# Per-slot expert MLP with residual, layer norm and pairwise rotation

A Trainium2 kernel in raw Bass, and a series of changes to it. Each change is traced through the code, then its result is given.

The kernel sorts the batch slots by expert, builds index tables on chip, then runs one slot per pipeline step: two matrix products with a GELU between them, a residual, a layer norm and a rotation. Activations and weights are split into scaled fp16 high and low parts, and the tensor engine sums three partial products in PSUM. SP transposes `x16` into `xT16` and `h16` into `hT16` by DMA; the scalar engine computes square sums, GELU and high parts; the vector engine computes scales, low parts, residual, norm and rotation. The pool engine streams and splits the next rank's weights into the other of two buffers. Counting semaphores order everything, together with the program order of each engine, in which one wait often covers several hazards.

## The inputs

The reference program's inputs, by name, type and shape:

~~~text
x: float32 [128, 128, 512]
itok_B_0_7: int32 [128]
condB_theta: float32 [128]
condB_phi: float32 [128]
L0_cond_Wi: float32 [8, 512, 2048]
L0_cond_bi: float32 [8, 2048]
L0_cond_Wo: float32 [8, 2048, 512]
L0_cond_bo: float32 [8, 512]
L0_cond_gamma: float32 [8, 512]
L0_cond_beta: float32 [8, 512]
~~~

## The kernel

This version passes the check below.

~~~python
import concourse.bass as bass
from concourse import mybir
from contextlib import ExitStack
F32 = mybir.dt.float32
F16 = mybir.dt.float16
I32 = mybir.dt.int32
ALU = mybir.AluOpType
ACT = mybir.ActivationFunctionType
AX = mybir.AxisListType
ADD_LANES = bass.bass_isa.ReduceOp.add
P = 128
BANK = 512
LN_EPS = 1e-12
EXP1 = 1 << 23
EXP2 = 1 << 24
SCALE, INVERSE, BOUND = 204, 50, 65
SCALE_F, INVERSE_F = 268, -14
TWO_PI_PARTS = (6.28125, 0.0019350051879882812, 3.0199159819567e-07)
TO_INTEGER = 1.5 * 2.0 ** 23
BELOW_PI = 3.1415925
class Steps:
    def __init__(self, engine, sem):
        self.engine, self.sem, self.n = engine, sem, 0
    def step(self, ins):
        ins.then_inc(self.sem, 1)
        self.n += 1
        self.engine.wait_ge(self.sem, self.n)
    def clear(self):
        self.engine.sem_clear(self.sem)
        self.n = 0
def expert_mlp_rotate_kernel(nc, x, itok, theta, phi, Wi, bi, Wo, bo, gamma, beta, out):
    S, T, H = x.shape
    E, _, I = Wi.shape
    KH, KI = H // P, I // P
    NB = I // BANK
    GC = KI // NB
    Q = 4
    QN = H * I // P // Q
    XB = 6
    HB = 2
    WO_SPLIT = 2
    assert T == P and S == P and H == BANK and E % 2 == 0 and NB == Q == KH
    ctx = ExitStack()
    with ctx:
        def sb(name, shape, dt=F32):
            return ctx.enter_context(nc.sbuf_tensor(name, shape, dt))
        def pb(name, shape, dt=F32):
            return ctx.enter_context(nc.psum_tensor(name, shape, dt))
        def sem(name):
            return ctx.enter_context(nc.semaphore(name))
        wi16 = sb("wi16", [P, 2, 2, KH, I], F16)
        wo16 = sb("wo16", [P, 2, 2, KI, H], F16)
        staged = sb("staged", [P, 2, QN])
        bi_all = sb("bi_all", [P, 2, I])
        bgb_all = sb("bgb_all", [P, 2, 3, H])
        hid = sb("hid", [P, I])
        h16 = sb("h16", [P, HB, 2, BANK], F16)
        hT16 = sb("hT16", [P, NB, 2, GC, P], F16)
        xbuf = sb("xbuf", [P, XB, H])
        x16 = sb("x16", [P, 2, H], F16)
        xT16 = sb("xT16", [P, 2, 2, KH, P], F16)
        y = sb("y", [P, H])
        turned = sb("turned", [P, H])
        rot = sb("rot", [P, S, 8])
        tab = sb("tab", [1, 3 * S + 2 * E + 1], I32)
        BATCH, RANK, BUF, EXPERT, BEFORE = 0, S, 2 * S, 3 * S, 3 * S + E
        tok = sb("tok", [P, 7])
        SS, SX, ZS, TM, TB = (tok[:, j:j + 1] for j in range(5))
        HSCALE = [tok[:, j:j + 1] for j in (5, 6)]
        inv = sb("inv", [P, XB, 2])
        ISX, ISH = range(2)
        ex = sb("ex", [P, 2, 4])
        IWI, AWI, NBI, IWO = range(4)
        wscale = sb("wscale", [P, 2])
        ln = sb("ln", [P, 16])
        consts = sb("consts", [P, 6], I32)
        pool_s = sb("pool_s", [P, 4])
        boot_ss = sb("boot_ss", [P, 2 * Q + 2])
        z_ps = pb("z_ps", [P, NB, BANK])
        o_ps = pb("o_ps", [P, 2, BANK])
        sq_ps = pb("sq_ps", [P, BANK])
        boot_ps = pb("boot_ps", [P, BANK])
        keys_i = hid[:, 0:129].bitcast(I32)
        iota_i = hid[:, 132:261].bitcast(I32)
        keys_e = hid[:, 264:393]
        keys_k = hid[:, 396:525]
        iota_f = hid[:, 528:657]
        less = hid[:, 660:788]
        onehot = hid[:, 792:920]
        onehot_r = hid[:, 924:924 + E]
        after_r = hid[:, 940:940 + E + 1]
        ones = hid[:, 960:961]
        cols = hid[:, 964:980]
        angle = hid[:, 980:1010]
        spread = hid[:, 1024:1024 + 4 * P]
        s_idx = sem("s_idx")
        s_angin = sem("s_angin")
        s_iota = sem("s_iota")
        s_pool = sem("s_pool")
        s_dve = sem("s_dve")
        s_act = sem("s_act")
        s_ang = sem("s_ang")
        s_sin = sem("s_sin")
        s_less = sem("s_less")
        s_rankp = sem("s_rankp")
        s_onehot = sem("s_onehot")
        s_tabp = sem("s_tabp")
        s_tables = sem("s_tables")
        s_braw = [sem(f"s_braw{i}") for i in range(2 * Q)]
        s_bsq = sem("s_bsq")
        s_bsqp = sem("s_bsqp")
        s_bsum = sem("s_bsum")
        s_bscale = sem("s_bscale")
        s_bhi = sem("s_bhi")
        s_blo = sem("s_blo")
        s_bpool = sem("s_bpool")
        s_bias = [sem(f"s_bias{i}") for i in range(2)]
        s_bgb = [sem(f"s_bgb{i}") for i in range(2)]
        s_bbias = sem("s_bbias")
        s_stage = [sem(f"s_stage{i}") for i in range(2)]
        s_wi = sem("s_wi")
        s_wo = sem("s_wo")
        s_x = [sem(f"s_x{i}") for i in range(2)]
        s_y = sem("s_y")
        s_sq = sem("s_sq")
        s_sx = sem("s_sx")
        s_xT = sem("s_xT")
        s_xhi = sem("s_xhi")
        s_xlo = sem("s_xlo")
        s_g1 = sem("s_g1")
        s_z = sem("s_z")
        s_gelu = sem("s_gelu")
        s_hT = [sem(f"s_hT{i}") for i in range(NB)]
        s_hhi = sem("s_hhi")
        s_hlo = [sem(f"s_hlo{i}") for i in range(NB)]
        s_g2 = sem("s_g2")
        s_res = sem("s_res")
        s_ln = sem("s_ln")
        s_done = sem("s_done")
        block = ctx.enter_context(nc.Block())
        def slot_value(engine, table, s, top, least=0):
            return engine.value_load(tab[0:1, bass.ds(s + table, 1)], min_val=least, max_val=top)
        def pipeline(engine, iteration):
            iteration(1, 1)
            iteration(2, 0)
            with engine.Fori(1, (S - 4) // 2) as i:
                iteration(i * 2 + 1, 1, True)
                iteration(i * 2 + 2, 0, True)
            for s in range(S - 3, S + 2):
                iteration(s, s % 2)
        def there(s, d, inner):
            return inner or 0 <= s + d < S
        def wi_quarter(e, q):
            return Wi[bass.ds(e, 1), q * P:(q + 1) * P, :].rearrange("e p n -> p (e n)")
        def wo_quarter(e, q):
            rows = slice(q * GC * P, (q + 1) * GC * P)
            return Wo[bass.ds(e, 1), rows, :].rearrange("e (c p) n -> p (e c) n", p=P)
        def by_rows(region):
            return region.rearrange("p (c n) -> p c n", n=H)
        def load_bi(queue, e, b, landed):
            queue.dma_start(bi_all[:, b, :], bi[bass.ds(e, 1), :].broadcast_to([P, I])).then_inc(landed, 16)
        def load_bgb(queue, e, b, landed):
            for j, v in enumerate((bo, gamma, beta)):
                queue.dma_start(bgb_all[:, b, j, :], v[bass.ds(e, 1), :].broadcast_to([P, H])).then_inc(landed, 16)
        @block.sync
        def _(sp):
            sp.dma_start(keys_i[:, 0:S], itok.partition_broadcast(P)).then_inc(s_idx, 16)
            sp.dma_start(keys_i[:, S:S + 1], itok.rearrange("(p o) -> p o", o=1)).then_inc(s_idx, 16)
            sp.dma_start(angle[:, 0:1], theta.rearrange("(p o) -> p o", o=1)).then_inc(s_angin, 16)
            sp.dma_start(angle[:, 1:2], phi.rearrange("(p o) -> p o", o=1)).then_inc(s_angin, 16)
            sp.wait_ge(s_tables, 1)
            e0 = slot_value(sp, EXPERT, 0, E - 1)
            raw = wi16[:, 1].rearrange("p a k n -> p (a k n)").bitcast(F32)
            for q in range(Q):
                sp.dma_start(raw[:, q * QN:(q + 1) * QN], wi_quarter(e0, q)).then_inc(s_braw[q], 16)
            load_bi(sp, e0, 0, s_bbias)
            load_bgb(sp, e0, 0, s_bbias)
            def transpose_x(k):
                sp.wait_ge(s_xlo, 1)
                sp.sem_clear(s_xlo)
                sp.dma_start_transpose(xT16[:, k].rearrange("p a k t -> p (a k) t"),
                                       x16[:].rearrange("p a n -> p (a n)")).then_inc(s_xT, 16)
            def transpose_h(n):
                sp.wait_ge(s_hlo[n], 1)
                sp.sem_clear(s_hlo[n])
                sp.dma_start_transpose(hT16[:, n].rearrange("p a c t -> p (a c) t"),
                                       h16[:, n % HB].rearrange("p a t -> p (a t)")).then_inc(s_hT[n], 16)
            def iteration(s, k, inner=False):
                if there(s, -1, inner):
                    transpose_h(NB - 1)
                if there(s, 1, inner):
                    transpose_x(1 - k)
                if there(s, 0, inner):
                    for n in range(NB - 1):
                        transpose_h(n)
            iteration(-1, 1)
            iteration(0, 0)
            pipeline(sp, iteration)
        @block.gpsimd
        def _(pool):
            g = nc.gpsimd
            chain = Steps(pool, s_pool)
            g.iota(iota_i[:, 0:S], [[1, S]], base=0, channel_multiplier=0)
            g.iota(iota_i[:, S:S + 1], [[1, 1]], base=0, channel_multiplier=1)
            for j, c in enumerate((EXP2, EXP1, SCALE * EXP1, INVERSE * EXP1, (INVERSE + 30) * EXP1,
                                   BOUND * EXP1)):
                last = g.memset(consts[:, j:j + 1], c)
            last.then_inc(s_iota, 1)
            def scale_of(ss, scale_out, outs, chain):
                c = consts
                chain.step(g.tensor_tensor(pool_s[:, 1:2].bitcast(I32), ss.bitcast(I32), c[:, 0:1], ALU.divide))
                chain.step(g.tensor_tensor(pool_s[:, 2:3].bitcast(I32), pool_s[:, 1:2].bitcast(I32), c[:, 1:2], ALU.mult))
                t = pool_s[:, 2:3].bitcast(I32)
                if scale_out is not None:
                    chain.step(g.tensor_tensor(scale_out.bitcast(I32), c[:, 2:3], t, ALU.subtract))
                for o, j in outs:
                    chain.step(g.tensor_tensor(o.bitcast(I32), t, c[:, j:j + 1], ALU.add))
            def scales(what, ss, b, chain):
                col = lambda k: ex[:, b, k:k + 1]
                if what == "wi":
                    scale_of(ss, wscale[:, 0:1], [(col(IWI), 3), (col(AWI), 4)], chain)
                elif what == "wo":
                    scale_of(ss, wscale[:, 1:2], [(col(IWO), 3)], chain)
                else:
                    scale_of(ss, None, [(col(NBI), 5)], chain)
            def boot_matrix(m):
                pool.wait_ge(s_bsum, m + 1)
                chain.step(g.partition_all_reduce(pool_s[:, 0:1], boot_ss[:, 2 * Q + m:2 * Q + m + 1], P, ADD_LANES))
                scales(("wi", "wo")[m], pool_s[:, 0:1], 0, chain)
                g.engine_nop().then_inc(s_bscale, 1)
            def boot_bias():
                pool.wait_ge(s_bbias, 64)
                for n in range(NB):
                    piece = bi_all[:, 0, n * BANK:(n + 1) * BANK]
                    chain.step(g.tensor_tensor((y if n else turned)[:], piece, piece, ALU.mult))
                    if n:
                        chain.step(g.tensor_tensor(turned[:], turned[:], y[:], ALU.add))
                w = BANK // 2
                while w:
                    chain.step(g.tensor_tensor(turned[:, 0:w], turned[:, 0:w], turned[:, w:2 * w], ALU.add))
                    w //= 2
                scales("bi", turned[:, 0:1], 0, chain)
                g.engine_nop().then_inc(s_bscale, 1)
            PIECE = 512
            def fold(acc):
                w = QN // 2
                while w:
                    chain.step(g.tensor_tensor(acc[:, 0:w], acc[:, 0:w], acc[:, w:2 * w], ALU.add))
                    w //= 2
                return acc[:, 0:1]
            def split(hi, lo, raw, scale):
                chain.step(g.tensor_scalar(hi, raw, scale, 1.0, ALU.mult, ALU.mult))
                chain.step(g.tensor_scalar(raw, raw, scale, 1.0, ALU.mult, ALU.mult))
                chain.step(g.tensor_tensor(lo, raw, hi, ALU.subtract))
            flat = lambda w, b: w[:, b].rearrange("p a k n -> p (a k n)")
            acc0 = flat(wo16, 0).bitcast(F32)[:, Q * QN // 2:Q * QN // 2 + QN]
            first_raw = flat(wi16, 1).bitcast(F32)[:, 0:QN]
            pool.wait_ge(s_braw[0], 16)
            chain.step(g.tensor_tensor(acc0, first_raw, first_raw, ALU.mult))
            chain.step(g.tensor_copy(boot_ss[:, 0:1], fold(acc0)))
            g.engine_nop().then_inc(s_bsqp, 1)
            boot_matrix(0)
            boot_bias()
            boot_matrix(1)
            for q in range(WO_SPLIT, Q):
                pool.wait_ge(s_braw[Q + q], 16)
                for at in range(q * QN, (q + 1) * QN, PIECE):
                    p = slice(at, at + PIECE)
                    split(flat(wo16, 0)[:, p], flat(wo16, 0)[:, Q * QN + at:Q * QN + at + PIECE],
                          flat(wo16, 1).bitcast(F32)[:, p], wscale[:, 1:2])
                g.engine_nop().then_inc(s_bpool, 1)
            pool.wait_ge(s_blo, Q + WO_SPLIT)
            g.engine_nop().then_inc(s_wo, 1)
            def rank(r, b):
                chain.clear()
                boot = r == 1
                e = slot_value(pool, EXPERT, r, E - 1)
                before = None if boot else slot_value(pool, BEFORE, r - 1, S, 1)
                def stage(j):
                    m, q = j // (2 * Q), j % Q
                    to = staged[:, j % 2, :]
                    if m == 0:
                        pool.dma_start(to, wi_quarter(e, q)).then_inc(s_stage[j % 2], 16)
                    else:
                        pool.dma_start(by_rows(to), wo_quarter(e, q)).then_inc(s_stage[j % 2], 16)
                def quarter(j):
                    pool.wait_ge(s_stage[j % 2], ((r - 1) * 2 * Q + j // 2 + 1) * 16)
                    return staged[:, j % 2, :]
                def used(j):
                    if j + 2 < 4 * Q:
                        stage(j + 2)
                stage(0)
                stage(1)
                j = 0
                for m, w in enumerate((wi16, wo16)):
                    hi = w[:, b, 0].rearrange("p k n -> p (k n)")
                    lo = w[:, b, 1].rearrange("p k n -> p (k n)")
                    room = lo.bitcast(F32)
                    acc, sq = room[:, 0:QN], room[:, QN:2 * QN]
                    for q in range(Q):
                        raw = quarter(j)
                        if j == 0 and not boot:
                            pool.wait_ge(s_res, before)
                        if j == 2 * Q and not boot:
                            pool.wait_ge(s_ln, before)
                        for at in range(0, QN, PIECE):
                            p = slice(at, at + PIECE)
                            to = (acc if q == 0 else sq)[:, p]
                            chain.step(g.tensor_tensor(to, raw[:, p], raw[:, p], ALU.mult))
                            if q:
                                chain.step(g.tensor_tensor(acc[:, p], acc[:, p], sq[:, p], ALU.add))
                        used(j)
                        if j == 0:
                            load_bi(pool, e, b, s_bias[b])
                        if j == 2 * Q:
                            load_bgb(pool, e, b, s_bgb[b])
                        j += 1
                    fold(acc)
                    chain.step(g.partition_all_reduce(pool_s[:, 0:1], acc[:, 0:1], P, ADD_LANES))
                    scales(("wi", "wo")[m], pool_s[:, 0:1], b, chain)
                    if m == 0:
                        pool.wait_ge(s_bias[b], (r + 1) // 2 * 16)
                        chain.step(g.tensor_tensor(acc, bi_all[:, b, :], bi_all[:, b, :], ALU.mult))
                        fold(acc)
                        scales("bi", acc[:, 0:1], b, chain)
                    for q in range(Q):
                        raw = quarter(j)
                        for at in range(0, QN, PIECE):
                            p, o = slice(at, at + PIECE), slice(q * QN + at, q * QN + at + PIECE)
                            split(hi[:, o], lo[:, o], raw[:, p], wscale[:, m:m + 1])
                        used(j)
                        j += 1
                    if m == 1:
                        pool.wait_ge(s_bgb[b], (r + 1) // 2 * 48)
                    g.engine_nop().then_inc((s_wi, s_wo)[m], 1)
            for r in range(1, E):
                rank(r, r % 2)
        @block.scalar
        def _(act):
            a = nc.scalar
            chain = Steps(act, s_act)
            def load_x(s, k, b):
                act.dma_start(xbuf[:, bass.ds(s % XB, 1), :].rearrange("p a n -> p (a n)"),
                              x[bass.ds(b, 1), :, :].rearrange("a t n -> t (a n)")).then_inc(s_x[k], 16)
            def x_of(s):
                return xbuf[:, bass.ds(s % XB, 1), :].rearrange("p a n -> p (a n)")
            def fetch_x(s, k):
                b = slot_value(act, BATCH, s, S - 1)
                if not isinstance(s, int) or s >= XB:
                    act.wait_ge(s_done, s - XB + 1)
                load_x(s, k, b)
            def sum_x(s, k):
                act.wait_ge(s_x[k], 16)
                act.sem_clear(s_x[k])
                a.activation(sq_ps[:], x_of(s), ACT.Square, accum_out=SS).then_inc(s_sq, 1)
            def hi_x(s):
                act.wait_ge(s_sx, 1)
                act.sem_clear(s_sx)
                a.activation(x16[:, 0, :], x_of(s), ACT.Copy, scale=SX).then_inc(s_xhi, 1)
            def gelu_bank(s, k, n):
                hb = hid[:, n * BANK:(n + 1) * BANK]
                act.wait_ge(s_z, s * NB + n + 1)
                a.activation(hb, hb, ACT.Gelu).then_inc(s_gelu, 1)
                act.wait_ge(s_gelu, s * NB + n + 1)
                if n >= HB:
                    act.wait_ge(s_hT[n - HB], (s + 1) * 16)
                elif not isinstance(s, int) or s >= 1:
                    act.wait_ge(s_hT[n - HB + NB], s * 16)
                a.activation(h16[:, n % HB, 0, :], hb, ACT.Copy, scale=HSCALE[k]).then_inc(s_hhi, 1)
            def store(s):
                b = slot_value(act, BATCH, s, S - 1)
                act.wait_ge(s_done, s + 1)
                act.dma_start(out[bass.ds(b, 1), :, :].rearrange("a t n -> t (a n)"), y[:]).then_inc(s_y, 16)
            def iteration(s, k, inner=False):
                ahead, here = there(s, 1, inner), there(s, 0, inner)
                if there(s, 2, inner):
                    fetch_x(s + 2, k)
                if ahead:
                    sum_x(s + 1, 1 - k)
                if here:
                    gelu_bank(s, k, 0)
                if ahead:
                    hi_x(s + 1)
                if here:
                    for n in range(1, NB):
                        gelu_bank(s, k, n)
                if there(s, -2, inner):
                    store(s - 2)
            raws = [w[:, 1].rearrange("p a k n -> p (a k n)").bitcast(F32) for w in (wi16, wo16)]
            his = [w[:, 0, 0].rearrange("p k n -> p (k n)") for w in (wi16, wo16)]
            drop = his[1].bitcast(F32)[:, 0:QN]
            def squares(m, q):
                act.wait_ge(s_braw[m * Q + q], 16)
                n = m * Q + q
                chain.step(a.activation(drop, raws[m][:, q * QN:(q + 1) * QN], ACT.Square,
                                        accum_out=boot_ss[:, n:n + 1]))
                a.nop().then_inc(s_bsq, 1)
            def hi_parts(m):
                act.wait_ge(s_bscale, (1, 3)[m])
                for q in range((Q, WO_SPLIT)[m]):
                    c = slice(q * QN, (q + 1) * QN)
                    a.activation(his[m][:, c], raws[m][:, c], ACT.Copy,
                                 scale=wscale[:, m:m + 1]).then_inc(s_bhi, 1)
            act.wait_ge(s_tables, 1)
            load_x(0, 0, slot_value(act, BATCH, 0, S - 1))
            act.wait_ge(s_tables, 2)
            e0 = slot_value(act, EXPERT, 0, E - 1)
            fetch_x(1, 1)
            sum_x(0, 0)
            squares(0, 1)
            hi_x(0)
            squares(0, 2)
            squares(0, 3)
            for q in range(Q):
                act.dma_start(by_rows(raws[1][:, q * QN:(q + 1) * QN]),
                              wo_quarter(e0, q)).then_inc(s_braw[Q + q], 16)
            act.wait_ge(s_ang, 1)
            a.activation(angle[:, 20:24], angle[:, 16:20], ACT.Sin).then_inc(s_sin, 1)
            hi_parts(0)
            for q in range(Q):
                squares(1, q)
            iteration(0, 0)
            hi_parts(1)
            pipeline(act, iteration)
            act.wait_ge(s_y, 16 * S)
        @block.vector
        def _(dve):
            v = nc.vector
            chain = Steps(dve, s_dve)
            step = chain.step
            step(v.memset(ones, 1.0))
            dve.wait_ge(s_idx, 32)
            dve.wait_ge(s_iota, 1)
            step(v.tensor_copy(keys_e, keys_i))
            step(v.tensor_copy(iota_f, iota_i))
            step(v.tensor_scalar(keys_k, keys_e, 0.0, float(E), ALU.is_lt, ALU.mult))
            step(v.tensor_tensor(keys_e, keys_e, keys_k, ALU.add))
            step(v.tensor_scalar(keys_e, keys_e, 0.0, E - 1.0, ALU.max, ALU.min))
            step(v.scalar_tensor_tensor(out=keys_k, in0=keys_e, scalar=float(S), in1=iota_f, op0=ALU.mult, op1=ALU.add))
            least = cols[0:1, 5:7].bitcast(I32)
            step(v.tensor_reduce(cols[0:1, 5:6], keys_k[0:1, 0:S], AX.X, ALU.min))
            step(v.tensor_copy(least[:, 1:2], cols[0:1, 5:6]))
            step(v.tensor_scalar(tab[0:1, EXPERT:EXPERT + 1], least[:, 1:2], S.bit_length() - 1, None, ALU.logical_shift_right))
            v.tensor_scalar(tab[0:1, BATCH:BATCH + 1], least[:, 1:2], S - 1, None, ALU.bitwise_and).then_inc(s_tables, 1)
            pos, start, first, rank, fe = (cols[:, j:j + 1] for j in range(5))
            e_col, k_col, i_col = keys_e[:, S:S + 1], keys_k[:, S:S + 1], iota_f[:, S:S + 1]
            step(v.tensor_scalar(less, keys_k[:, 0:S], k_col, None, ALU.is_lt))
            step(v.reduce_sum(pos, less, AX.X))
            step(v.tensor_scalar(less, keys_e[:, 0:S], e_col, None, ALU.is_lt))
            step(v.reduce_sum(start, less, AX.X))
            step(v.tensor_tensor(first, pos, start, ALU.is_equal))
            step(v.tensor_tensor(fe, first, e_col, ALU.mult))
            step(v.tensor_scalar(onehot, iota_f[:, 0:S], pos, None, ALU.is_equal))
            v.tensor_scalar(less, keys_e[:, 0:S], e_col, None, ALU.is_gt).then_inc(s_less, 1)
            dve.wait_ge(s_rankp, 1)
            step(v.tensor_copy(rank, boot_ps[:, 0:1]))
            step(v.tensor_scalar(onehot_r, iota_f[:, 0:E], rank, None, ALU.is_equal))
            step(v.tensor_scalar(after_r, iota_f[:, 0:E + 1], rank, None, ALU.is_gt))
            v.engine_nop().then_inc(s_onehot, 1)
            dve.wait_ge(s_tabp, 1)
            v.tensor_copy(tab[0:1, BATCH + 1:BATCH + S], boot_ps[0:1, 1:S])
            v.tensor_copy(tab[0:1, EXPERT + 1:EXPERT + E], boot_ps[0:1, 2 * S + 1:2 * S + E])
            v.tensor_copy(tab[0:1, BEFORE:BEFORE + E + 1], boot_ps[0:1, 3 * S:3 * S + E + 1])
            step(v.tensor_copy(tab[0:1, RANK:RANK + S], boot_ps[0:1, S:2 * S]))
            step(v.tensor_scalar(tab[0:1, BUF:BUF + S], tab[0:1, RANK:RANK + S], 1, None, ALU.bitwise_and))
            v.engine_nop().then_inc(s_tables, 1)
            def row(tile, b, cols=slice(None)):
                cols = cols if isinstance(cols, tuple) else (cols,)
                return tile[(slice(None), bass.ds(b, 1), *cols)].rearrange("p a n -> p (a n)")
            def as_int(ap):
                return ap.bitcast(I32)
            def scale_x(s):
                dve.wait_ge(s_sq, s + 1)
                if not isinstance(s, int) or s >= 1:
                    dve.wait_ge(s_xhi, s)
                step(v.tensor_scalar(as_int(TM), as_int(SS), 24, None, ALU.logical_shift_right))
                step(v.tensor_scalar(as_int(row(inv, s % XB, slice(ISX, ISX + 1))), as_int(TM),
                                     float(EXP1), float(INVERSE * EXP1), ALU.mult, ALU.add))
                step(v.tensor_scalar(as_int(SX), as_int(TM), float(-EXP1), float(SCALE * EXP1),
                                     ALU.mult, ALU.add))
                v.engine_nop().then_inc(s_sx, 1)
            def scale_h(s, k, b):
                isx = row(inv, s % XB, slice(ISX, ISX + 1))
                ish = row(inv, s % XB, slice(ISH, ISH + 1))
                of = lambda k: row(ex, b, slice(k, k + 1))
                step(v.tensor_scalar(TB, isx, of(AWI), of(NBI), ALU.mult, ALU.add))
                step(v.tensor_scalar(as_int(TM), as_int(TB), 23, None, ALU.logical_shift_right))
                step(v.tensor_scalar(as_int(HSCALE[k]), as_int(TM), float(-EXP1), float(SCALE_F * EXP1), ALU.mult, ALU.add))
                step(v.tensor_scalar(as_int(ish), as_int(TM), float(EXP1), float(INVERSE_F * EXP1), ALU.mult, ALU.add))
                step(v.tensor_scalar(ZS, isx, of(IWI), None, ALU.mult))
            def z_bank(s, n, b):
                dve.wait_ge(s_g1, s * NB + n + 1)
                hb = slice(n * BANK, (n + 1) * BANK)
                v.scalar_tensor_tensor(out=hid[:, hb], in0=z_ps[:, n, :], scalar=ZS,
                                       in1=row(bi_all, b, hb), op0=ALU.mult, op1=ALU.add).then_inc(s_z, 1)
            def lo_x(s):
                dve.wait_ge(s_xhi, s + 1)
                v.scalar_tensor_tensor(out=x16[:, 1, :], in0=row(xbuf, s % XB), scalar=SX, in1=x16[:, 0, :],
                                       op0=ALU.mult, op1=ALU.subtract).then_inc(s_xlo, 1)
            def lo_group(s, k, n):
                hb = slice(n * BANK, (n + 1) * BANK)
                dve.wait_ge(s_hhi, s * NB + n + 1)
                v.scalar_tensor_tensor(out=h16[:, n % HB, 1, :], in0=hid[:, hb], scalar=HSCALE[k], in1=h16[:, n % HB, 0, :],
                                       op0=ALU.mult, op1=ALU.subtract).then_inc(s_hlo[n], 1)
            os, mean, var, t, rstd = ln[:, 0:1], ln[:, 1:2], ln[:, 2:3], ln[:, 3:4], ln[:, 4:5]
            def residual(s, k, b):
                dve.wait_ge(s_g2, s + 1)
                step(v.tensor_scalar(os, row(inv, s % XB, slice(ISH, ISH + 1)), row(ex, b, slice(IWO, IWO + 1)), None, ALU.mult))
                xr = row(xbuf, s % XB)
                v.scalar_tensor_tensor(out=xr, in0=o_ps[:, k, :], scalar=os, in1=xr, op0=ALU.mult, op1=ALU.add).then_inc(s_res, 1)
            def moments(s, b):
                xr = row(xbuf, s % XB)
                dve.wait_ge(s_res, s + 1)
                step(v.tensor_tensor(xr, xr, row(bgb_all, b, (0, slice(None))), ALU.add))
                step(v.bn_stats(ln[:, 8:14], xr))
                step(v.bn_aggr(ln[:, 1:3], ln[:, 8:14]))
                step(v.tensor_scalar(var, var, LN_EPS, None, ALU.add))
            def root():
                step(v.tensor_scalar(as_int(t), as_int(var), 1, None, ALU.logical_shift_right))
                step(v.tensor_scalar(as_int(rstd), as_int(t), -1.0, float(0x5F3759DF), ALU.mult, ALU.add))
                for _ in range(3):
                    step(v.tensor_scalar(t, rstd, rstd, var, ALU.mult, ALU.mult))
                    step(v.tensor_scalar(t, t, -0.5, 1.5, ALU.mult, ALU.add))
                    step(v.tensor_scalar(rstd, rstd, t, None, ALU.mult))
            def normalise(s, b):
                xr = row(xbuf, s % XB)
                step(v.scalar_tensor_tensor(out=xr, in0=xr, scalar=mean, in1=row(bgb_all, b, (1, slice(None))), op0=ALU.subtract, op1=ALU.mult))
                v.scalar_tensor_tensor(out=xr, in0=xr, scalar=rstd, in1=row(bgb_all, b, (2, slice(None))), op0=ALU.mult, op1=ALU.add).then_inc(s_ln, 1)
            quads = lambda ap: ap.rearrange("p (d f) -> p d f", f=4)
            pairs = lambda ap: ap.rearrange("p (d f) -> p d f", f=2)
            def rotate_products(s, inner):
                table = lambda k: rot[:, bass.ds(s, 1), k:k + 4].to_broadcast([P, H // 4, 4])
                xr = row(xbuf, s % XB)
                dve.wait_ge(s_ln, s + 1)
                step(v.tensor_tensor(quads(turned[:]), quads(xr), table(4), ALU.mult))
                if inner or s >= 1:
                    dve.wait_ge(s_y, s * 16)
                step(v.tensor_tensor(quads(y[:]), quads(xr), table(0), ALU.mult))
            def rotate_sums():
                step(v.tensor_tensor(pairs(y[:])[:, :, 0], pairs(y[:])[:, :, 0], pairs(turned[:])[:, :, 1], ALU.add))
                v.tensor_tensor(pairs(y[:])[:, :, 1], pairs(y[:])[:, :, 1], pairs(turned[:])[:, :, 0], ALU.add).then_inc(s_done, 1)
            def iteration(s, k, inner=False):
                chain.clear()
                ahead, here = there(s, 1, inner), there(s, 0, inner)
                back, last = there(s, -1, inner), there(s, -2, inner)
                b = r = b2 = None
                if here and not inner and s == 0:
                    b, r = 0, 0
                elif here:
                    b, r = slot_value(dve, BUF, s, 1), slot_value(dve, RANK, s, E - 1)
                if last:
                    b2 = slot_value(dve, BUF, s - 2, 1)
                    residual(s - 2, k, b2)
                if here:
                    dve.wait_ge(s_wi, r + 1)
                    scale_h(s, k, b)
                if last:
                    moments(s - 2, b2)
                if here:
                    z_bank(s, 0, b)
                if ahead:
                    scale_x(s + 1)
                if back:
                    lo_group(s - 1, 1 - k, NB - 1)
                if last:
                    root()
                    normalise(s - 2, b2)
                if here:
                    z_bank(s, 1, b)
                if ahead:
                    lo_x(s + 1)
                if here:
                    lo_group(s, k, 0)
                if last:
                    rotate_products(s - 2, inner)
                if here:
                    z_bank(s, 2, b)
                    lo_group(s, k, 1)
                if last:
                    rotate_sums()
                if here:
                    z_bank(s, 3, b)
                    lo_group(s, k, 2)
            raws = [w[:, 1].rearrange("p a k n -> p (a k n)").bitcast(F32) for w in (wi16, wo16)]
            his = [w[:, 0, 0].rearrange("p k n -> p (k n)") for w in (wi16, wo16)]
            los = [w[:, 0, 1].rearrange("p k n -> p (k n)") for w in (wi16, wo16)]
            def total(m):
                dve.wait_ge(s_bsq, (Q - 1, 2 * Q - 1)[m])
                if m == 0:
                    dve.wait_ge(s_bsqp, 1)
                step(v.reduce_sum(boot_ss[:, 2 * Q + m:2 * Q + m + 1], boot_ss[:, m * Q:(m + 1) * Q], AX.X))
                v.engine_nop().then_inc(s_bsum, 1)
            def lo_parts(m):
                for q in range((Q, WO_SPLIT)[m]):
                    c = slice(q * QN, (q + 1) * QN)
                    dve.wait_ge(s_bhi, m * Q + q + 1)
                    v.scalar_tensor_tensor(out=los[m][:, c], in0=raws[m][:, c], scalar=wscale[:, m:m + 1],
                                           in1=his[m][:, c], op0=ALU.mult, op1=ALU.subtract).then_inc(s_blo, 1)
                dve.wait_ge(s_blo, (Q, Q + WO_SPLIT)[m])
            scale_x(0)
            lo_x(0)
            dve.wait_ge(s_angin, 32)
            turns, r = angle[:, 4:6], angle[:, 8:10]
            step(v.tensor_scalar(turns, angle[:, 0:2], 1.0 / 6.283185307179586, TO_INTEGER, ALU.mult, ALU.add))
            step(v.tensor_scalar(turns, turns, -TO_INTEGER, None, ALU.add))
            step(v.tensor_copy(r, angle[:, 0:2]))
            for part in TWO_PI_PARTS:
                step(v.scalar_tensor_tensor(out=r, in0=turns, scalar=-part, in1=r, op0=ALU.mult, op1=ALU.add))
            step(v.tensor_scalar(angle[:, 18:20], r, BELOW_PI, -BELOW_PI, ALU.min, ALU.max))
            step(v.scalar_tensor_tensor(out=r, in0=angle[:, 18:20], scalar=-1.0, in1=angle[:, 18:20],
                                        op0=ALU.mult, op1=ALU.max))
            v.tensor_scalar(angle[:, 16:18], r, -1.0, 1.5707963267948966, ALU.mult, ALU.add).then_inc(s_ang, 1)
            total(0)
            dve.wait_ge(s_sin, 1)
            for j in range(4):
                step(v.tensor_copy(spread[:, j * P:(j + 1) * P], angle[:, 20 + j:21 + j].to_broadcast([P, P])))
            v.engine_nop().then_inc(s_onehot, 1)
            lo_parts(0)
            v.engine_nop().then_inc(s_wi, 1)
            dve.wait_ge(s_tabp, 2)
            for col, src, sign in ((0, 0, 1), (1, 0, 1), (2, 1, 1), (3, 1, 1), (4, 2, -1), (5, 2, 1), (6, 3, -1), (7, 3, 1)):
                step(v.tensor_scalar(rot[:, :, col], o_ps[:, 0, src * S:(src + 1) * S], float(sign), None, ALU.mult))
            total(1)
            dve.wait_ge(s_bscale, 2)
            iteration(0, 0)
            lo_parts(1)
            pipeline(dve, iteration)
        @block.tensor
        def _(pe):
            t = nc.tensor
            fe, first, rank = cols[:, 4:5], cols[:, 2:3], cols[:, 3:4]
            pe.wait_ge(s_less, 1)
            t.matmul(boot_ps[:, 0:1], less, first, start=True, stop=True).then_inc(s_rankp, 1)
            pe.wait_ge(s_onehot, 1)
            t.matmul(boot_ps[0:1, 0:S], iota_f[:, S:S + 1], onehot, start=True, stop=True)
            t.matmul(boot_ps[0:1, S:2 * S], rank, onehot, start=True, stop=True)
            t.matmul(boot_ps[0:1, 2 * S:2 * S + E], fe, onehot_r, start=True, stop=True)
            t.matmul(boot_ps[0:1, 3 * S:3 * S + E + 1], ones, after_r, start=True, stop=True).then_inc(s_tabp, 1)
            pe.wait_ge(s_tables, 2)
            PASSES = ((1, 0), (0, 1), (0, 0))
            def first_product_by_quarters():
                for k in range(KH):
                    pe.wait_ge(s_blo, k + 1)
                    for n in range(NB):
                        cs = slice(n * BANK, (n + 1) * BANK)
                        for a, w in PASSES:
                            last = t.matmul(z_ps[:, n, :], xT16[:, 0, a, k, :], wi16[:, 0, w, k, cs],
                                            start=(k == 0 and (a, w) == PASSES[0]),
                                            stop=(k == KH - 1 and (a, w) == PASSES[-1]))
                        if k == KH - 1:
                            last.then_inc(s_g1, 1)
            def first_product(s, j, n, b):
                pe.wait_ge(s_z, (s - 1) * NB + n + 1)
                cs = slice(n * BANK, (n + 1) * BANK)
                for k in range(KH):
                    for a, w in PASSES:
                        last = t.matmul(z_ps[:, n, :], xT16[:, j, a, k, :], wi16[:, bass.ds(b, 1), w, k, cs],
                                        start=(k == 0 and (a, w) == PASSES[0]),
                                        stop=(k == KH - 1 and (a, w) == PASSES[-1]))
                last.then_inc(s_g1, 1)
            def wait_boot_wo(q):
                if q < WO_SPLIT:
                    pe.wait_ge(s_blo, Q + q + 1)
                else:
                    pe.wait_ge(s_bpool, q - WO_SPLIT + 1)
            def second_product(s, j, n, b):
                pe.wait_ge(s_hT[n], (s + 1) * 16)
                for c in range(GC):
                    for a, w in PASSES:
                        last = t.matmul(o_ps[:, j, :], hT16[:, n, a, c, :], wo16[:, bass.ds(b, 1), w, n * GC + c, :],
                                        start=(n == 0 and c == 0 and (a, w) == PASSES[0]),
                                        stop=(n == NB - 1 and c == GC - 1 and (a, w) == PASSES[-1]))
                if n == NB - 1:
                    last.then_inc(s_g2, 1)
            def iteration(s, k, inner=False):
                back, here = there(s, -1, inner), there(s, 0, inner)
                boot = not inner and s == 1
                b = b1 = r1 = None
                if back:
                    b1 = slot_value(pe, BUF, s - 1, 1)
                    if not boot:
                        r1 = slot_value(pe, RANK, s - 1, E - 1)
                if here:
                    b, r = slot_value(pe, BUF, s, 1), slot_value(pe, RANK, s, E - 1)
                    pe.wait_ge(s_xT, (s + 1) * 16)
                    pe.wait_ge(s_wi, r + 1)
                for n in range(NB):
                    if here:
                        first_product(s, k, n, b)
                    if boot:
                        wait_boot_wo(n)
                    elif back and n == 0:
                        pe.wait_ge(s_wo, r1 + 1)
                        if inner or s >= 3:
                            pe.wait_ge(s_res, s - 2)
                    if back:
                        second_product(s - 1, 1 - k, n, b1)
            pe.wait_ge(s_onehot, 2)
            for j in range(4):
                last = t.matmul(o_ps[:, 0, j * S:(j + 1) * S], spread[:, j * P:(j + 1) * P], onehot, start=True, stop=True)
            last.then_inc(s_tabp, 1)
            pe.wait_ge(s_xT, 16)
            first_product_by_quarters()
            pipeline(pe, iteration)
_INS = ["x", "itok_B_0_7", "condB_theta", "condB_phi", "L0_cond_Wi", "L0_cond_bi", "L0_cond_Wo",
        "L0_cond_bo", "L0_cond_gamma", "L0_cond_beta"]
def kernel(**inputs):
    import numpy as np
    import concourse.bacc as bacc
    from concourse import mybir as mb
    from concourse.bass_utils import run_bass_kernel_spmd
    nc = bacc.Bacc("TRN2", target_bir_lowering=False, num_devices=1,
                   dynamic_dma_scratch_size=1024)
    arrays, args = {}, []
    for name in _INS:
        a = np.ascontiguousarray(inputs[name])
        arrays[f"in_{name}"] = a
        args.append(nc.dram_tensor(f"in_{name}", a.shape, mb.dt.from_np(a.dtype), kind="ExternalInput").ap())
    shape = arrays["in_x"].shape
    args.append(nc.dram_tensor("out", shape, mb.dt.float32, kind="ExternalOutput").ap())
    expert_mlp_rotate_kernel(nc, *args)
    result = run_bass_kernel_spmd(nc, [arrays], core_ids=[0])
    return result.results[0]["out"]
~~~

## The check

Each version is built for the chip and then run in the instruction-level simulator with its race detector on. The run must end, and the outputs must be finite and agree with the reference within bounds. A version can fail by a data race (a PSUM bank conflict among them), a semaphore race, a deadlock, NaN or inf, wrong values, a read of memory that it has not written, or a refusal by the build. The simulator fills memory that was never written with NaN and refuses most reads of bytes that still belong to an earlier tile.

## Change 1, to the kernel above

~~~diff
--- before.py
+++ after.py
@@ -186,10 +186,10 @@
                 sp.dma_start_transpose(hT16[:, n].rearrange("p a c t -> p (a c) t"),
                                        h16[:, n % HB].rearrange("p a t -> p (a t)")).then_inc(s_hT[n], 16)
             def iteration(s, k, inner=False):
+                if there(s, 1, inner):
+                    transpose_x(1 - k)
                 if there(s, -1, inner):
                     transpose_h(NB - 1)
-                if there(s, 1, inner):
-                    transpose_x(1 - k)
                 if there(s, 0, inner):
                     for n in range(NB - 1):
                         transpose_h(n)
@@ -357,8 +357,10 @@
                 act.wait_ge(s_sx, 1)
                 act.sem_clear(s_sx)
                 a.activation(x16[:, 0, :], x_of(s), ACT.Copy, scale=SX).then_inc(s_xhi, 1)
-            def gelu_bank(s, k, n):
+            def gelu_bank(s, k, n, ahead):
                 hb = hid[:, n * BANK:(n + 1) * BANK]
+                if ahead and n == NB - 1:
+                    act.wait_ge(s_xT, (s + 2) * 16)
                 act.wait_ge(s_z, s * NB + n + 1)
                 a.activation(hb, hb, ACT.Gelu).then_inc(s_gelu, 1)
                 act.wait_ge(s_gelu, s * NB + n + 1)
@@ -372,18 +374,16 @@
                 act.wait_ge(s_done, s + 1)
                 act.dma_start(out[bass.ds(b, 1), :, :].rearrange("a t n -> t (a n)"), y[:]).then_inc(s_y, 16)
             def iteration(s, k, inner=False):
-                ahead, here = there(s, 1, inner), there(s, 0, inner)
-                if there(s, 2, inner):
-                    fetch_x(s + 2, k)
+                ahead, here = there(s, 2, inner), there(s, 0, inner)
+                if there(s, 3, inner):
+                    fetch_x(s + 3, 1 - k)
                 if ahead:
-                    sum_x(s + 1, 1 - k)
+                    sum_x(s + 2, k)
                 if here:
-                    gelu_bank(s, k, 0)
+                    for n in range(NB):
+                        gelu_bank(s, k, n, ahead)
                 if ahead:
-                    hi_x(s + 1)
-                if here:
-                    for n in range(1, NB):
-                        gelu_bank(s, k, n)
+                    hi_x(s + 2)
                 if there(s, -2, inner):
                     store(s - 2)
             raws = [w[:, 1].rearrange("p a k n -> p (a k n)").bitcast(F32) for w in (wi16, wo16)]
@@ -407,16 +407,20 @@
             e0 = slot_value(act, EXPERT, 0, E - 1)
             fetch_x(1, 1)
             sum_x(0, 0)
+            fetch_x(2, 0)
             squares(0, 1)
             hi_x(0)
             squares(0, 2)
             squares(0, 3)
+            sum_x(1, 1)
             for q in range(Q):
                 act.dma_start(by_rows(raws[1][:, q * QN:(q + 1) * QN]),
                               wo_quarter(e0, q)).then_inc(s_braw[Q + q], 16)
             act.wait_ge(s_ang, 1)
             a.activation(angle[:, 20:24], angle[:, 16:20], ACT.Sin).then_inc(s_sin, 1)
             hi_parts(0)
+            act.wait_ge(s_xT, 16)
+            hi_x(1)
             for q in range(Q):
                 squares(1, q)
             iteration(0, 0)
@@ -548,9 +552,13 @@
                     b, r = 0, 0
                 elif here:
                     b, r = slot_value(dve, BUF, s, 1), slot_value(dve, RANK, s, E - 1)
+                if ahead:
+                    lo_x(s + 1)
                 if last:
                     b2 = slot_value(dve, BUF, s - 2, 1)
                     residual(s - 2, k, b2)
+                if back:
+                    lo_group(s - 1, 1 - k, NB - 1)
                 if here:
                     dve.wait_ge(s_wi, r + 1)
                     scale_h(s, k, b)
@@ -558,19 +566,15 @@
                     moments(s - 2, b2)
                 if here:
                     z_bank(s, 0, b)
-                if ahead:
-                    scale_x(s + 1)
-                if back:
-                    lo_group(s - 1, 1 - k, NB - 1)
+                if here:
+                    lo_group(s, k, 0)
                 if last:
                     root()
                     normalise(s - 2, b2)
                 if here:
                     z_bank(s, 1, b)
-                if ahead:
-                    lo_x(s + 1)
-                if here:
-                    lo_group(s, k, 0)
+                if there(s, 2, inner):
+                    scale_x(s + 2)
                 if last:
                     rotate_products(s - 2, inner)
                 if here:
@@ -611,6 +615,7 @@
                                         op0=ALU.mult, op1=ALU.max))
             v.tensor_scalar(angle[:, 16:18], r, -1.0, 1.5707963267948966, ALU.mult, ALU.add).then_inc(s_ang, 1)
             total(0)
+            scale_x(1)
             dve.wait_ge(s_sin, 1)
             for j in range(4):
                 step(v.tensor_copy(spread[:, j * P:(j + 1) * P], angle[:, 20 + j:21 + j].to_broadcast([P, P])))
~~~

The change runs the `x` preparation a slot earlier, moves `lo_x` and `lo_group` forward on the vector engine, and issues `transpose_x` before `transpose_h(NB - 1)`. Two things are to be checked: whether `hi_x(s + 2)` overwrites `x16` only after `transpose_x` has read slot `s + 1`, and whether the waits on `s_xT`, `s_xhi`, `s_hhi` and `s_hlo` form no cycle across the engines.

`gelu_bank` with `n == NB - 1` waits for `s_xT` at `(s + 2) * 16`, the transposes of slots 0 to `s + 1`, and `hi_x(s + 2)` follows it on the scalar engine; `hi_x(1)` stands behind `act.wait_ge(s_xT, 16)`. Slot `s + 2` cannot be transposed before that `hi_x`, so the count is exact and `x16` is safe.

`lo_x(s + 1)` needs `hi_x(s + 1)`, issued after the `gelu_bank` calls of scalar iteration `s - 1`, or before iteration 0 for slot 1. SP then takes `s_xlo` and `s_hlo[3]` in the order in which the vector engine raises them. These waits point backwards, so no cycle forms.

What decides is `hT16[:, 0]`. In tensor iteration 1, `second_product` reads it for slot 0 just after `first_product` of slot 1, bank 0. `lo_group(1, 1, 0)` follows `z_bank(1, 0, b)`, which waits for `s_g1` at 5, the increment of that first product. Count 6, which lies behind the read, is awaited only by the later `z_bank(1, 1, b)`. So `transpose_h(0)` of slot 1 may overwrite `hT16[:, 0]` while slot 0 is still being multiplied: a data race.

Verdict: it fails with a data race.

Result: the version failed with a data race.

~~~text
RaceCondition: Single-core race (core 0)
WRITE(hT16) without proper synchronization with prior op READ(hT16) which is PE instruction #70, but this WRITE is only synchronized with PE instructions through #69. The current op is SDMA packets on HWDGE queue of SP (qSPDynamicHW) engines 0,1,2,3,4,5,6,7,8,9,10,11,12,13,14,15 (#19 on engine 0).
Prior Instruction I-6269 :  PE Matmult out=[dt.float32@o_ps_set:[[1024, 128], [1, 512]]] in=[dt.float16@wo16_set:R[PE_tmp_6267][[32768, 128], [1, 512]], dt.float16@hT16_set+512:[[4096, 128], [1, 128]]] start_tensor_calc=True stop_tensor_calc=False tile_size=(128, 128) tile_position=(0, 0) 
Current Instruction I-121 :  SP DmaTransposeAnt out=[dt.float16@hT16_set:[[4096, 128], [128, 8], [1, 128]]] in=[dt.float16@h16_set:[[2048, 128], [1, 1024]]] tile_src_rows=16 tile_src_cols=128  update:S[s_hT0]+=16
~~~

## Change 2, to the kernel above

~~~diff
--- before.py
+++ after.py
@@ -186,10 +186,10 @@
                 sp.dma_start_transpose(hT16[:, n].rearrange("p a c t -> p (a c) t"),
                                        h16[:, n % HB].rearrange("p a t -> p (a t)")).then_inc(s_hT[n], 16)
             def iteration(s, k, inner=False):
+                if there(s, 1, inner):
+                    transpose_x(1 - k)
                 if there(s, -1, inner):
                     transpose_h(NB - 1)
-                if there(s, 1, inner):
-                    transpose_x(1 - k)
                 if there(s, 0, inner):
                     for n in range(NB - 1):
                         transpose_h(n)
@@ -357,8 +357,10 @@
                 act.wait_ge(s_sx, 1)
                 act.sem_clear(s_sx)
                 a.activation(x16[:, 0, :], x_of(s), ACT.Copy, scale=SX).then_inc(s_xhi, 1)
-            def gelu_bank(s, k, n):
+            def gelu_bank(s, k, n, ahead):
                 hb = hid[:, n * BANK:(n + 1) * BANK]
+                if ahead and n == NB - 1:
+                    act.wait_ge(s_xT, (s + 2) * 16)
                 act.wait_ge(s_z, s * NB + n + 1)
                 a.activation(hb, hb, ACT.Gelu).then_inc(s_gelu, 1)
                 act.wait_ge(s_gelu, s * NB + n + 1)
@@ -372,18 +374,16 @@
                 act.wait_ge(s_done, s + 1)
                 act.dma_start(out[bass.ds(b, 1), :, :].rearrange("a t n -> t (a n)"), y[:]).then_inc(s_y, 16)
             def iteration(s, k, inner=False):
-                ahead, here = there(s, 1, inner), there(s, 0, inner)
-                if there(s, 2, inner):
-                    fetch_x(s + 2, k)
+                ahead, here = there(s, 2, inner), there(s, 0, inner)
+                if there(s, 3, inner):
+                    fetch_x(s + 3, 1 - k)
                 if ahead:
-                    sum_x(s + 1, 1 - k)
-                if here:
-                    gelu_bank(s, k, 0)
+                    sum_x(s + 2, k)
+                if here:
+                    for n in range(NB):
+                        gelu_bank(s, k, n, ahead)
                 if ahead:
-                    hi_x(s + 1)
-                if here:
-                    for n in range(1, NB):
-                        gelu_bank(s, k, n)
+                    hi_x(s + 2)
                 if there(s, -2, inner):
                     store(s - 2)
             raws = [w[:, 1].rearrange("p a k n -> p (a k n)").bitcast(F32) for w in (wi16, wo16)]
@@ -407,16 +407,20 @@
             e0 = slot_value(act, EXPERT, 0, E - 1)
             fetch_x(1, 1)
             sum_x(0, 0)
+            fetch_x(2, 0)
             squares(0, 1)
             hi_x(0)
             squares(0, 2)
             squares(0, 3)
+            sum_x(1, 1)
             for q in range(Q):
                 act.dma_start(by_rows(raws[1][:, q * QN:(q + 1) * QN]),
                               wo_quarter(e0, q)).then_inc(s_braw[Q + q], 16)
             act.wait_ge(s_ang, 1)
             a.activation(angle[:, 20:24], angle[:, 16:20], ACT.Sin).then_inc(s_sin, 1)
             hi_parts(0)
+            act.wait_ge(s_xT, 16)
+            hi_x(1)
             for q in range(Q):
                 squares(1, q)
             iteration(0, 0)
@@ -548,9 +552,13 @@
                     b, r = 0, 0
                 elif here:
                     b, r = slot_value(dve, BUF, s, 1), slot_value(dve, RANK, s, E - 1)
+                if ahead:
+                    lo_x(s + 1)
                 if last:
                     b2 = slot_value(dve, BUF, s - 2, 1)
                     residual(s - 2, k, b2)
+                if back:
+                    lo_group(s - 1, 1 - k, NB - 1)
                 if here:
                     dve.wait_ge(s_wi, r + 1)
                     scale_h(s, k, b)
@@ -558,17 +566,15 @@
                     moments(s - 2, b2)
                 if here:
                     z_bank(s, 0, b)
-                if ahead:
-                    scale_x(s + 1)
-                if back:
-                    lo_group(s - 1, 1 - k, NB - 1)
+                if here:
+                    lo_group(s, k, 0)
                 if last:
                     root()
                     normalise(s - 2, b2)
                 if here:
                     z_bank(s, 1, b)
-                if ahead:
-                    lo_x(s + 1)
+                if there(s, 2, inner):
+                    scale_x(s + 2)
                 if here:
                     lo_group(s, k, 0)
                 if last:
@@ -611,6 +617,7 @@
                                         op0=ALU.mult, op1=ALU.max))
             v.tensor_scalar(angle[:, 16:18], r, -1.0, 1.5707963267948966, ALU.mult, ALU.add).then_inc(s_ang, 1)
             total(0)
+            scale_x(1)
             dve.wait_ge(s_sin, 1)
             for j in range(4):
                 step(v.tensor_copy(spread[:, j * P:(j + 1) * P], angle[:, 20 + j:21 + j].to_broadcast([P, P])))
~~~

The change prepares `x` a slot earlier, puts `transpose_x` first, and calls `lo_group(s, k, 0)` both after `z_bank(s, 0, b)` and after `scale_x(s + 2)`. Two things are to be checked: whether every `s_hlo[0]` increment is matched to one `transpose_h(0)` that reads settled `h16` bytes, and whether `x16` and `SX` are rewritten only after their last readers for the previous slot.

Each `lo_group(s, k, 0)` writes `h16[:, 0, 1, :]` and adds 1 to `s_hlo[0]`. The vector iteration calls it twice, while SP makes one `transpose_h(0)` per slot. In slot 0 the first call releases the transpose, which reads `h16[:, 0]`. The vector engine then passes `z_bank(0, 1, b)` (`s_g1` at 2) and `scale_x(2)` (`s_sq` at 3, `s_xhi` at 2), finds `s_hhi` at 1 already met, and writes the same half again. The transpose's end shows in `s_hT[0]`, whose waiters, `gelu_bank` for bank 2 and `second_product`, both come after this point. The write and the transpose's read are unordered.

A surplus `s_hlo[0]` could also release slot 1's transpose early, and the first call in slot 1 does not wait for the `second_product` read of `hT16[:, 0]`. Both need slot 1, so the overlap in slot 0 comes first.

`hi_x(s + 2)` follows the wait for `s_xT` at `(s + 2) * 16`; `scale_x(s + 2)` waits for `s_xhi` at `s + 2` and follows `lo_x(s + 1)`. `x16` and `SX` hold, but the race on `h16` stands.

Verdict: it fails with a data race.

Result: the version failed with a data race.

~~~text
RaceCondition: Single-core race (core 0)
WRITE(h16) without proper synchronization with prior op READ(h16) that updates s_hT0 to 16, but this WRITE only waited on s_hT0 >= 0. The prior op is SDMA packets on HWDGE queue of SP (qSPDynamicHW) engines 0,1,2,3,4,5,6,7,8,9,10,11,12,13,14,15 (#14 on engine 0).
Prior Instruction I-106 :  SP DmaTransposeAnt out=[dt.float16@hT16_set:[[4096, 128], [128, 8], [1, 128]]] in=[dt.float16@h16_set:[[2048, 128], [1, 1024]]] tile_src_rows=16 tile_src_cols=128  update:S[s_hT0]+=16
[cut]
~~~

## Change 3, to the kernel above

~~~diff
--- before.py
+++ after.py
@@ -330,8 +330,6 @@
                             split(hi[:, o], lo[:, o], raw[:, p], wscale[:, m:m + 1])
                         used(j)
                         j += 1
-                    if m == 1:
-                        pool.wait_ge(s_bgb[b], (r + 1) // 2 * 48)
                     g.engine_nop().then_inc((s_wi, s_wo)[m], 1)
             for r in range(1, E):
                 rank(r, r % 2)
~~~

The change removes the pool's wait on `s_bgb[b]` before it increments `s_wo`, leaving the `load_bgb` transfers without a wait of their own. Two things are to be checked: whether the remaining pool waits, such as those on `s_stage`, order the `bgb_all` writes before the reads in `moments` and `normalise`, and whether successive `load_bgb` calls on one buffer `b` stay ordered without `s_bgb`.

At `j == 2 * Q`, that is 8, `used(j)` issues `stage(10)` and then `load_bgb` issues its three transfers on the same pool queue. `stage(11)` is issued at `j` 9, behind them, and `quarter(11)` waits for its full 16 on `s_stage[1]`; `stage(13)` comes only after that wait, so no other transfer fills the count. The Trainium skill's page "DMA: Bandwidth & Descriptors" states that a pool-issued DMA has all 16 engines post an increment, and that each increment lands only after every earlier write from its engine. All `bgb_all` bytes have thus landed by `j` 11, before `s_wo` is raised after `j` 15. `second_product` waits for `s_wo` at `r1 + 1`, its `s_g2` releases `residual`, and `moments` and `normalise` follow. The reads are ordered.

The next load into buffer `b` is made by rank `r + 2`, after `quarter(11)` of rank `r`, so the two sets of writes are ordered. It also follows the wait for `s_ln` at `before`, which counts every slot of ranks up to `r`, so the old readers have finished. `s_bgb` orders nothing that is needed.

Verdict: it passes the check.

Result: the version passed the check.

## Change 4, on top of change 3

~~~diff
--- before.py
+++ after.py
@@ -115,7 +115,6 @@
         s_blo = sem("s_blo")
         s_bpool = sem("s_bpool")
         s_bias = [sem(f"s_bias{i}") for i in range(2)]
-        s_bgb = [sem(f"s_bgb{i}") for i in range(2)]
         s_bbias = sem("s_bbias")
         s_stage = [sem(f"s_stage{i}") for i in range(2)]
         s_wi = sem("s_wi")
@@ -157,9 +156,8 @@
             return Wo[bass.ds(e, 1), rows, :].rearrange("e (c p) n -> p (e c) n", p=P)
         def by_rows(region):
             return region.rearrange("p (c n) -> p c n", n=H)
-        def load_bi(queue, e, b, landed):
+        def load_biases(queue, e, b, landed):
             queue.dma_start(bi_all[:, b, :], bi[bass.ds(e, 1), :].broadcast_to([P, I])).then_inc(landed, 16)
-        def load_bgb(queue, e, b, landed):
             for j, v in enumerate((bo, gamma, beta)):
                 queue.dma_start(bgb_all[:, b, j, :], v[bass.ds(e, 1), :].broadcast_to([P, H])).then_inc(landed, 16)
         @block.sync
@@ -173,8 +171,7 @@
             raw = wi16[:, 1].rearrange("p a k n -> p (a k n)").bitcast(F32)
             for q in range(Q):
                 sp.dma_start(raw[:, q * QN:(q + 1) * QN], wi_quarter(e0, q)).then_inc(s_braw[q], 16)
-            load_bi(sp, e0, 0, s_bbias)
-            load_bgb(sp, e0, 0, s_bbias)
+            load_biases(sp, e0, 0, s_bbias)
             def transpose_x(k):
                 sp.wait_ge(s_xlo, 1)
                 sp.sem_clear(s_xlo)
@@ -311,15 +308,13 @@
                                 chain.step(g.tensor_tensor(acc[:, p], acc[:, p], sq[:, p], ALU.add))
                         used(j)
                         if j == 0:
-                            load_bi(pool, e, b, s_bias[b])
-                        if j == 2 * Q:
-                            load_bgb(pool, e, b, s_bgb[b])
+                            load_biases(pool, e, b, s_bias[b])
                         j += 1
                     fold(acc)
                     chain.step(g.partition_all_reduce(pool_s[:, 0:1], acc[:, 0:1], P, ADD_LANES))
                     scales(("wi", "wo")[m], pool_s[:, 0:1], b, chain)
                     if m == 0:
-                        pool.wait_ge(s_bias[b], (r + 1) // 2 * 16)
+                        pool.wait_ge(s_bias[b], (r + 1) // 2 * 64)
                         chain.step(g.tensor_tensor(acc, bi_all[:, b, :], bi_all[:, b, :], ALU.mult))
                         fold(acc)
                         scales("bi", acc[:, 0:1], b, chain)
~~~

The change merges `load_bi` and `load_bgb` into `load_biases`, issued after the first `Wi` quarter, and counts all four transfers on `s_bias[b]`. Two things are to be checked: whether the 64-per-load wait on `s_bias[b]` covers every `bi_all` and `bgb_all` write before its readers, and whether `moments` and `normalise` have finished with `bgb_all[:, b]` when the pool, past its `s_res` wait, reloads it.

`load_biases` issues four transfers of 16 on `s_bias[b]`, and `(r + 1) // 2 * 64` gives 64 for ranks 1 and 2 and 128 for ranks 3 and 4. The pool makes this wait before it squares `bi_all` and raises `s_wi`. `z_bank` reads behind `s_wi` at `r + 1`, and `moments` and `normalise` of the same slot run two vector iterations later. Every new write is covered before its readers.

Rank 2 reloads buffer 0, which rank 0 used. Its `before` is the number N of rank 0 slots. In vector iteration N + 1, `residual` of slot N - 1 raises `s_res` to N. Only afterwards do the `s_wi` wait, `scale_h`, and `moments` come, where `bgb_all[:, 0, 0]` is added, then `normalise`, which reads the other two rows and raises `s_ln`.

The pool passes `s_res` at `j == 0` and issues `load_biases` in that same step; its wait on `s_ln` stands at `j == 2 * Q`, eight quarters later. The `bo` transfer into `bgb_all[:, 0, 0]` is therefore unordered with the read in `moments`: a data race.

Verdict: it fails with a data race.

Result: the version failed with a data race.

~~~text
RaceCondition: Single-core race (core 0)
WRITE(bgb_all) without proper synchronization with prior op READ(bgb_all) which is DVE instruction #684, but this WRITE is only synchronized with DVE instructions through #678. The current op is SDMA packets on SWDGE queue 0 (qPoolDynamic) engines 0,1,2,3,4,5,6,7,8,9,10,11,12,13,14,15 (#24 on engine 0).
Prior Instruction I-5217 : DVE TensorTensor out=[dt.float32@xbuf_set:R[DVE_tmp_5176][[3072, 128], [1, 512]]] in=[dt.float32@xbuf_set:R[DVE_tmp_5176][[3072, 128], [1, 512]], dt.float32@bgb_all_set:R[DVE_tmp_5222][[3072, 128], [1, 512]]] op=AluOpType.add  update:S[s_dve]++1
[cut]
~~~

## Change 5, to the kernel above

~~~diff
--- before.py
+++ after.py
@@ -186,10 +186,10 @@
                 sp.dma_start_transpose(hT16[:, n].rearrange("p a c t -> p (a c) t"),
                                        h16[:, n % HB].rearrange("p a t -> p (a t)")).then_inc(s_hT[n], 16)
             def iteration(s, k, inner=False):
+                if there(s, 1, inner):
+                    transpose_x(1 - k)
                 if there(s, -1, inner):
                     transpose_h(NB - 1)
-                if there(s, 1, inner):
-                    transpose_x(1 - k)
                 if there(s, 0, inner):
                     for n in range(NB - 1):
                         transpose_h(n)
@@ -357,8 +357,10 @@
                 act.wait_ge(s_sx, 1)
                 act.sem_clear(s_sx)
                 a.activation(x16[:, 0, :], x_of(s), ACT.Copy, scale=SX).then_inc(s_xhi, 1)
-            def gelu_bank(s, k, n):
+            def gelu_bank(s, k, n, ahead):
                 hb = hid[:, n * BANK:(n + 1) * BANK]
+                if ahead and n == NB - 1:
+                    act.wait_ge(s_xT, (s + 2) * 16)
                 act.wait_ge(s_z, s * NB + n + 1)
                 a.activation(hb, hb, ACT.Gelu).then_inc(s_gelu, 1)
                 act.wait_ge(s_gelu, s * NB + n + 1)
@@ -372,18 +374,16 @@
                 act.wait_ge(s_done, s + 1)
                 act.dma_start(out[bass.ds(b, 1), :, :].rearrange("a t n -> t (a n)"), y[:]).then_inc(s_y, 16)
             def iteration(s, k, inner=False):
-                ahead, here = there(s, 1, inner), there(s, 0, inner)
-                if there(s, 2, inner):
-                    fetch_x(s + 2, k)
+                ahead, here = there(s, 2, inner), there(s, 0, inner)
+                if there(s, 3, inner):
+                    fetch_x(s + 3, 1 - k)
                 if ahead:
-                    sum_x(s + 1, 1 - k)
+                    sum_x(s + 2, k)
                 if here:
-                    gelu_bank(s, k, 0)
+                    for n in range(NB):
+                        gelu_bank(s, k, n, ahead)
                 if ahead:
-                    hi_x(s + 1)
-                if here:
-                    for n in range(1, NB):
-                        gelu_bank(s, k, n)
+                    hi_x(s + 2)
                 if there(s, -2, inner):
                     store(s - 2)
             raws = [w[:, 1].rearrange("p a k n -> p (a k n)").bitcast(F32) for w in (wi16, wo16)]
@@ -407,16 +407,20 @@
             e0 = slot_value(act, EXPERT, 0, E - 1)
             fetch_x(1, 1)
             sum_x(0, 0)
+            fetch_x(2, 0)
             squares(0, 1)
             hi_x(0)
             squares(0, 2)
             squares(0, 3)
+            sum_x(1, 1)
             for q in range(Q):
                 act.dma_start(by_rows(raws[1][:, q * QN:(q + 1) * QN]),
                               wo_quarter(e0, q)).then_inc(s_braw[Q + q], 16)
             act.wait_ge(s_ang, 1)
             a.activation(angle[:, 20:24], angle[:, 16:20], ACT.Sin).then_inc(s_sin, 1)
             hi_parts(0)
+            act.wait_ge(s_xT, 16)
+            hi_x(1)
             for q in range(Q):
                 squares(1, q)
             iteration(0, 0)
@@ -548,6 +552,8 @@
                     b, r = 0, 0
                 elif here:
                     b, r = slot_value(dve, BUF, s, 1), slot_value(dve, RANK, s, E - 1)
+                if ahead:
+                    lo_x(s + 1)
                 if last:
                     b2 = slot_value(dve, BUF, s - 2, 1)
                     residual(s - 2, k, b2)
@@ -558,8 +564,6 @@
                     moments(s - 2, b2)
                 if here:
                     z_bank(s, 0, b)
-                if ahead:
-                    scale_x(s + 1)
                 if back:
                     lo_group(s - 1, 1 - k, NB - 1)
                 if last:
@@ -567,8 +571,8 @@
                     normalise(s - 2, b2)
                 if here:
                     z_bank(s, 1, b)
-                if ahead:
-                    lo_x(s + 1)
+                if there(s, 2, inner):
+                    scale_x(s + 2)
                 if here:
                     lo_group(s, k, 0)
                 if last:
@@ -611,6 +615,7 @@
                                         op0=ALU.mult, op1=ALU.max))
             v.tensor_scalar(angle[:, 16:18], r, -1.0, 1.5707963267948966, ALU.mult, ALU.add).then_inc(s_ang, 1)
             total(0)
+            scale_x(1)
             dve.wait_ge(s_sin, 1)
             for j in range(4):
                 step(v.tensor_copy(spread[:, j * P:(j + 1) * P], angle[:, 20 + j:21 + j].to_broadcast([P, P])))
~~~

The change prepares `x` a slot earlier, moves `lo_x(s + 1)` to the head of the vector iteration, and issues `transpose_x` before `transpose_h(NB - 1)`. Two things are to be checked: whether the order of `lo_x`, `lo_group(s - 1, 1 - k, NB - 1)` and the transposes lets every wait be met, and whether the `s_xT` wait in `gelu_bank` keeps `hi_x(s + 2)` off `x16` until slot `s + 1` is transposed.

`lo_x(s + 1)` heads vector iteration `s` and waits for `s_xhi` at `s + 2`. For `s` of at least 1 that `hi_x` is in scalar iteration `s - 1`, behind `gelu_bank` of slot `s - 1`, bank 3, whose inputs come from vector and SP iterations `s - 1`. SP's first wait in iteration `s`, on `s_xlo`, is thus met. Next, `transpose_h(NB - 1)` needs `lo_group(s - 1, 1 - k, NB - 1)`, behind `z_bank(s, 0, b)`; its first product needs slot `s` transposed, which SP did in iteration `s - 1`. No wait points forward. At the start, `scale_x(1)` finds `s_sq` at 2 from `sum_x(1, 1)`.

The earlier `lo_x` follows `z_bank(s - 1, 3, b)`, with `s_g1` at `4 * s`, so slot `s - 1` has left its half of `xT16`. `z_bank(s, 0, b)` likewise lies behind the last read of `hT16[:, 3]`.

`gelu_bank` for bank 3 waits for `s_xT` at `(s + 2) * 16`, slots 0 to `s + 1`. Slot `s + 2` cannot count yet, since its transpose needs `hi_x(s + 2)`, which follows. `x16` is free when rewritten, and `act.wait_ge(s_xT, 16)` does the same for `hi_x(1)`.

Verdict: it passes the check.

Result: the version passed the check.
